# A change to a kernel

A Trainium2 kernel in raw Bass. Each change is traced through the code before it is run; then its result is given, and at the end why.

## The inputs

From the reference program:

~~~python
kernel_name = 'mk_gnn_resnorm_d4_gnn_r16_d8a6ab'
~~~

The reference program's inputs, by name, type and shape:

~~~text
x: float32 [6250, 128]
src: int32 [206250]
dst: int32 [206250]
edge_attr_50: float32 [206250, 50]
edge_type_16: int32 [206250]
edge_weight: float32 [206250]
node_type_8: int32 [6250]
L0_gnn_W: float32 [128, 128]
L0_gnn_att_src: float32 [4, 32]
L0_gnn_att_dst: float32 [4, 32]
L0_gnn_gat_bias: float32 [128]
L0_gnn_skip_W: float32 [128, 128]
L0_gnn_skip_b: float32 [128]
L0_gnn_ln_g: float32 [128]
L0_gnn_ln_b: float32 [128]
L1_gnn_Wlin: float32 [128, 128]
L1_gnn_blin: float32 [128]
L1_gnn_gamma: float32 [128]
L1_gnn_beta: float32 [128]
L1_gnn_Wg: float32 [128, 128]
L1_gnn_bg: float32 [128]
L2_gnn_type_emb: float32 [8, 128]
L2_gnn_Wk: float32 [256, 128]
L2_gnn_Wq: float32 [256, 128]
L2_gnn_Wv: float32 [256, 128]
L2_gnn_rel_scale: float32 [16, 8]
L2_gnn_Wo: float32 [128, 128]
L2_gnn_bo: float32 [128]
L2_gnn_Wskip: float32 [256, 128]
L2_gnn_gamma: float32 [128]
L2_gnn_beta: float32 [128]
L3_gnn_mlp_w1: float32 [128, 50]
L3_gnn_mlp_b1: float32 [128]
L3_gnn_mlp_w2: float32 [128, 128]
L3_gnn_mlp_b2: float32 [128]
L3_gnn_lin1_w: float32 [128, 128]
L3_gnn_lin2_w: float32 [128, 128]
L3_gnn_lin2_b: float32 [128]
L3_gnn_lin_w: float32 [128, 128]
L3_gnn_lin_b: float32 [128]
~~~

## The kernel

This version passes the check below. Parts that the changes do not touch are left out, as marked.

~~~python
from contextlib import ExitStack
import numpy as np
import concourse.bass as bass
from concourse import mybir
F32 = mybir.dt.float32
BF16 = mybir.dt.bfloat16
I32 = mybir.dt.int32
U32 = mybir.dt.uint32
ALU = mybir.AluOpType
ACT = mybir.ActivationFunctionType
AX = mybir.AxisListType
P = 128
N = 6250
E = 206250
KT = 4
SLOTS = 4
ROUND = KT * SLOTS
NR = -(-E // (P * ROUND))
T = NR * ROUND
EP = T * P
CT = 10
PARTS = 2
PT = CT // PARTS
PN = PT * P
QN = PN // 2
CN = CT * P
NC = -(-(N + P) // CN)
NP = NC * CN
NT = NP // P
# ... lines 30 to 32 left out
H0, C0 = 4, 32
H2, C2 = 8, 16
ROW0 = P + 2 * H0
TP = -(-T // P)
Z0 = 2 * H0 + 1
QR = ROUND * H0
# ... lines 39 to 44 stand in the diff
SP_CAP = 20.0
TW = 6470
class Steps:
    def __init__(self, engine, sem, base=0):
        self.engine, self.sem, self.base, self.n = engine, sem, base, 0
    def mark(self, ins):
        ins.then_inc(self.sem, 1)
        self.n += 1
    def settle(self):
        self.engine.wait_ge(self.sem, self.base + self.n)
    def link(self, ins):
        self.mark(ins)
        self.settle()
class Arena:
    def __init__(self, tensor, lo, hi):
        self.t, self.at, self.hi = tensor, lo, hi
    def take(self, *dims, parts=P, dtype=F32):
        n = int(np.prod(dims))
        words = n if dtype in (F32, I32, U32) else -(-n // 2)
        v = self.t[0:parts, self.at:self.at + words]
        self.at += words
        assert self.at <= self.hi, (self.at, self.hi)
        if dtype != F32:
            v = v.bitcast(dtype)
# ... lines 69 to 72 left out
def over(ap, *shape):
    while len(ap.shape) < len(shape):
        ap = ap.unsqueeze(len(ap.shape))
    return ap.to_broadcast(list(shape))
def build(nc, a, out):
    ctx = ExitStack()
    with ctx:
# ... lines 80 to 82 left out
        def sem(name):
            layer_sems.append(nc.alloc_semaphore(name=name))
            return layer_sems[-1]
        passed = {e: nc.alloc_semaphore(name=f"passed_{e}") for e in ("sync", "gpsimd", "scalar", "vector", "tensor")}
        def met(engine):
            name = {nc.sync: "sync", nc.gpsimd: "gpsimd", nc.scalar: "scalar", nc.vector: "vector", nc.tensor: "tensor"}[engine]
            engine.sem_inc(passed[name], 1)
# ... lines 90 to 93 left out
        def sems(name, n=SLOTS):
            return [sem(f"{name}{b}") for b in range(n)]
# ... lines 96 to 100 left out
        kv_d = scratch("hgt_kv_table", (NP, 2 * P))
        q_d = scratch("hgt_q_table", (NP, P))
# ... lines 103 to 106 left out
        xT = sb("xT", [P, NP])
        xn = sb("xn", [P, NT, P])
        AC = sb("AC", [P, T * 2 * H0])
        PM = sb("PM", [P, T * H2])
        TMP = sb("TMP", [P, TW])
# ... lines 112 to 115 left out
        iota_p = sb("iota_p", [P, 1])
        ident = sb("ident", [P, P])
# ... lines 118 to 120 left out
        dinv = sb("dinv", [P, NT])
        degs = sb("degs", [P, 3, NT])
        deg, dgc, dgw = degs[:, 0, :], degs[:, 1, :], degs[:, 2, :]
        WA = sb("WA", [P, 3 * P])
        WB = sb("WB", [P, 5 * P])
        rows = sb("rows", [P, 3 * P])
        cols = sb("cols", [P, 16])
        typ = sb("typ", [P, 5 * P])
# ... lines 129 to 133 left out
        PS = [ctx.enter_context(nc.psum_tensor(f"ps{i}", [P, 2, 512], F32)) for i in range(4)]
        def psv(i, *dims, parts=P):
            v = PS[i][0:parts, :, :].rearrange("p a b -> p (a b)")
            n = int(np.prod(dims))
            names = "abcd"[:len(dims)]
            v = v[:, 0:n]
            return v if len(dims) == 1 else v.rearrange(
                f"p ({' '.join(names)}) -> p {' '.join(names)}", **dict(zip(names, dims)))
# ... lines 142 to 144 left out
        acc1 = AC[:, 0:NP]
        hkeep = AC[:, NP:2 * NP].rearrange("p (t f) -> p t f", f=P)
        def table_rows(d, c, width):
            return d[bass.ds(c * CN, CN), 0:width].rearrange("(t p) f -> p t f", p=P)
# ... lines 149 to 156 left out
        c0, v0, w_ready, rows_ready, brk_done, mm, evac, st0 = (sem("start_consts"), sem("start_dve"), sem("start_w_ready"), sem("start_rows_ready"),
            sem("start_breaks"), sem("start_h"), sem("start_h_copied"), sem("start_stores"))
        A = Arena(TMP, 0, TW)
# ... lines 160 to 180 left out
        A = Arena(AC, 0, T * 2 * H0)
# ... lines 182 to 190 left out
        with nc.Block() as block:
            @block.sync
            def _(sp):
# ... lines 194 to 203 left out
                lo = 0
                for hi in STORED:
# ... lines 206 to 208 left out
                    lo = hi
# ... lines 210 to 254 left out
            def _(pe):
                pe.wait_ge(w_ready, 1)
                for n in range(GROUPS):
                    for t in group_tiles(n):
                        if t % CT == 0:
                            pe.wait_ge(ld_x[t // CT], 16)
                        if t == n * GROUP and n >= 8:
                            pe.wait_ge(evac, n - 7)
                        m = nc.tensor.matmul(group_bank(n)[:, t % GROUP * ROW0:(t % GROUP + 1) * ROW0], xT[:, t * P:(t + 1) * P], W_ext, start=True, stop=True)
                    m.then_inc(mm, 1)
# ... lines 265 to 327 left out
        def newton(dve, s, r, v, w):
            s.link(dve.tensor_tensor(w, r, r, ALU.mult))
            s.link(dve.tensor_tensor(w, w, v, ALU.mult))
            s.link(dve.tensor_scalar(w, w, -0.5, 1.5, ALU.mult, ALU.add))
            s.link(dve.tensor_tensor(r, r, w, ALU.mult))
        def rstd_act(act, ln_done, vr, rs, var_ready, rstd_ready, count, extra=0):
            act.wait_ge(var_ready, count + 1)
            nc.scalar.activation(rs, vr, ACT.Ln).then_inc(ln_done, 1)
            act.wait_ge(ln_done, count + 1 + extra)
            nc.scalar.activation(rs, rs, ACT.Exp, scale=-0.5).then_inc(rstd_ready, 1)
# ... lines 338 to 380 left out
        A = Arena(PM, T, T * H2)
# ... lines 382 to 388 left out
        A = Arena(TMP, 0, TW)
# ... lines 390 to 428 left out
        with nc.Block() as block:
# ... lines 430 to 482 left out
            def _(pe):
                pe.sem_inc(agg, AHEAD)
                pe.sem_inc(ad_mm, 2)
                def program(narrow):
# ... lines 487 to 502 left out
                    def sums(i, b, par):
# ... lines 504 to 509 left out
                        for k in range(KT):
                            o, row_ = oh[:, b, k, :], g[:, par, b * KT + k, :]
                            bank, c, start, stop = sum_place(narrow, b, k)
# ... lines 513 to 586 left out
            def _(dve):
# ... lines 588 to 601 left out
                def program(narrow):
                    def add_half(i, h):
                        at = acc2[:, :, bass.ds(first_node(dve, i * ROUND), P)]
# ... lines 605 to 611 left out
                    def rescale_first(i):
                        at = acc2[:, :, bass.ds(first_node(dve, i * ROUND), P)]
# ... lines 614 to 688 left out
        ld, staged, mm, read, used, fs, acts, vrdy, rrdy, lnd, xt, xc = (sem("gat_end_loads"), sem("gat_end_staged"), sem("gat_end_products"),
            sem("gat_end_read"), sem("gat_end_used"), sem("gat_end_dve"), sem("gat_end_exp"), sem("gat_end_var"), sem("gat_end_rstd"),
            sem("gat_end_ln"), sem("gat_end_x_t"), sem("gat_end_x_copied"))
        A = Arena(PM, 0, T * H2)
        rb = A.take(4, P)
        bsum = A.take(P)
        xs = A.take(CN)
        ac = A.take(CN)
# ... lines 697 to 701 left out
        sm, vr, rs = A.take(CT), A.take(CT), A.take(CT)
        def residual_out(dve, s, t, q, sm, vr, rs, vrdy, rrdy, c, per, j, xnew):
            s.link(dve.tensor_tensor(t, t, xn[:, bass.ds(c * CT, CT), :], ALU.add))
            layer_norm(dve, s, t, q, sm, vr, rs, vrdy, rrdy, c * per + j)
            met(dve)
            s.link(dve.tensor_copy(xn[:, bass.ds(c * CT, CT), :], t))
        def part(j):
            return slice(j * PT, (j + 1) * PT)
        def transpose_x(pe, t, banks, xt):
            for j in range(PARTS):
                for k in range(PT):
                    m = nc.tensor.transpose(psv(banks[j], PT, P)[:, k, :], t[:, j * PT + k, :], ident[:, :])
                m.then_inc(xt, 1)
        def keep_x(act, c, banks, xt, xc):
            for j in range(PARTS):
                act.wait_ge(xt, PARTS * c + j + 1)
                met(act)
                nc.scalar.copy(xT[:, bass.ds(c * CN + j * PN, PN)], psv(banks[j], PN)).then_inc(xc, 1)
        with nc.Block() as block:
            @block.sync
            def _(sp):
                for j, n_ in enumerate(("L0_gnn_gat_bias", "L0_gnn_skip_b", "L0_gnn_ln_g", "L0_gnn_ln_b")):
                    sp.dma_start(rb[:, j, :], row_bc(n_)).then_inc(ld, 16)
                sp.wait_ge(ld, 64)
# ... lines 726 to 770 left out
            def _(dve):
# ... lines 772 to 774 left out
                per = 60
                with dve.Fori(0, NC) as c:
# ... lines 777 to 790 left out
                    for j in range(PARTS):
                        tj = t[:, part(j), :]
                        dve.wait_ge(mm, 7 * c + 3 + 3 * j)
                        if j == 0:
                            dve.wait_ge(xc, PARTS * (c + 1))
# ... lines 796 to 809 left out
                    dve.sem_inc(fs, per - s.n)
                    dve.sem_inc(used, 1)
        layer_ends()
        ld, staged, mm, lin, bs, bact, used, stored, row_free = (sem("gcn_loads"), sem("gcn_staged"), sem("gcn_products"), sem("gcn_linear"),
            sem("gcn_dve"), sem("gcn_act"), sem("gcn_used"), sem("gcn_stored"), sem("gcn_row_free"))
        A = Arena(TMP, 0, TW)
        ys = A.take(CN)
        hrow = A.take(CT, P)
        A = Arena(PM, 0, T * H2)
        x1 = A.take(NP)
        sq = A.take(N)
        with nc.Block() as block:
            @block.sync
            def _(sp):
                for j, n_ in enumerate(("L1_gnn_Wlin_T", "L1_gnn_Wg_T")):
                    sp.dma_start(WA[:, j * P:(j + 1) * P], a[n_]).then_inc(ld, 16)
                for j, n_ in enumerate(("L1_gnn_blin", "L1_gnn_gamma", "L1_gnn_beta")):
                    sp.dma_start(cols[:, j:j + 1], col_in(n_)).then_inc(ld, 16)
                sp.sem_inc(row_free, 1)
                with sp.Fori(0, NC) as c:
                    sp.wait_ge(used, c + 2)
                    met(sp)
                    sp.dma_start(table_rows(tab1_d, c, P), hrow).then_inc(stored, 16)
                    sp.wait_ge(stored, 16 * (c + 1))
                    sp.sem_inc(row_free, 1)
            @block.tensor
            def _(pe):
                pe.wait_ge(ld, 80)
                with pe.Fori(0, NC) as c:
                    for j in range(PARTS):
                        pe.wait_ge(lin, PARTS * c + j + 1)
# ... lines 841 to 843 left out
                with pe.Fori(0, NC) as c:
                    pe.wait_ge(staged, c + 1)
                    pe.wait_ge(used, c + 1)
# ... lines 847 to 850 left out
            def _(act):
                act.sem_inc(lin, PARTS)
                act.wait_ge(ld, 80)
                with act.Fori(0, NC) as c:
                    for j in range(PARTS):
                        act.wait_ge(mm, PARTS * c + j + 1)
                        met(act)
                        nc.scalar.activation(x1[:, bass.ds(c * CN + j * PN, PN)].rearrange("p (a b) -> p a b", a=2), PS[j][:, :, 0:QN],
                                             ACT.Identity, bias=cols[:, 0:1]).then_inc(lin, 1)
                act.wait_ge(bs, 3)
                nc.scalar.activation(sq, x1[:, 0:N], ACT.Square, accum_out=cols[:, 4:5]).then_inc(bact, 1)
                act.wait_ge(bs, 5)
                nc.scalar.activation(cols[:, 6:7], cols[:, 5:6], ACT.Ln).then_inc(bact, 1)
                nc.scalar.activation(dinv[:, :], deg, ACT.Ln).then_inc(bact, 1)
                act.wait_ge(bact, 3)
                nc.scalar.activation(cols[:, 6:7], cols[:, 6:7], ACT.Exp, scale=-0.5).then_inc(bact, 1)
                nc.scalar.activation(dinv[:, :], dinv[:, :], ACT.Exp, scale=-0.5).then_inc(bact, 1)
                act.wait_ge(bs, 16)
                with act.Fori(0, NC) as c:
                    act.wait_ge(mm, PARTS * NC + c)
                    met(act)
                    nc.scalar.copy(ys, x1[:, bass.ds(c * CN, CN)]).then_inc(staged, 1)
            @block.vector
            def _(dve):
                s = Steps(dve, bs)
                dve.wait_ge(lin, PARTS * (NC + 1))
                s.link(dve.tensor_reduce(cols[:, 3:4], x1[:, 0:N], AX.X, ALU.add))
                s.link(dve.tensor_scalar(cols[:, 3:4], cols[:, 3:4], -1.0 / N, None, ALU.mult))
                s.link(dve.tensor_scalar(x1, x1, cols[:, 3:4], None, ALU.add))
                dve.wait_ge(bact, 1)
                s.link(dve.tensor_scalar(cols[:, 5:6], cols[:, 4:5], 1.0 / N, BN_EPS, ALU.mult, ALU.add))
                s.link(dve.tensor_copy(dgc, deg))
                dve.wait_ge(bact, 5)
                newton(dve, s, cols[:, 6:7], cols[:, 5:6], cols[:, 7:8])
                newton(dve, s, dinv[:, :], dgc, dgw)
                s.link(dve.tensor_tensor(cols[:, 6:7], cols[:, 6:7], cols[:, 1:2], ALU.mult))
                s.link(dve.tensor_scalar(x1, x1, cols[:, 6:7], cols[:, 2:3], ALU.mult, ALU.add))
                s.link(dve.scalar_tensor_tensor(x1, x1, 0.01, x1, ALU.mult, ALU.max))
                assert s.n == 16
                dve.sem_inc(used, 1)
                with dve.Fori(0, NC) as c:
                    s = Steps(dve, bs, PARTS * c + 16)
                    dve.wait_ge(mm, PARTS * NC + c + 1)
                    dve.wait_ge(row_free, c + 1)
                    for j in range(PARTS):
                        s.link(dve.tensor_tensor(hrow[:, part(j), :], psv(2 + j, PT, P), over(dinv[:, bass.ds(c * CT + j * PT, PT)], P, PT, P), ALU.mult))
                    met(dve)
                    dve.tensor_copy(hkeep[:, bass.ds(c * CT, CT), :], hrow).then_inc(used, 1)
        idx_ready, gath, oh_done, agg, acc_step = sems("gcn_idx"), sems("gcn_gathered"), sem("gcn_onehot"), sem("gcn_sums"), sem("gcn_added")
        ty_ready, ty_done, rel_mm, rel_kept, rel_stored = (sems("gcn_edge_types", 2), sem("gcn_type_onehot"), sem("gcn_rel_product"), sem("gcn_rel_kept"),
                                                           sems("gcn_rel_stored", 2))
        A = Arena(TMP, 0, TW)
        idx = A.take(SLOTS, KT, dtype=U32)
        g = A.take(SLOTS, KT, P)
# ... lines 905 to 910 stand in the diff
        rel_ps = [PS[2][:, j, 0:KT * H2].rearrange("p (k h) -> p k h", h=H2) for j in range(2)]
        with nc.Block() as block:
            @block.sync
            def _(sp):
                def load_idx(i, b):
                    sp.dma_start(idx[:, b, :], a["src_et"][:, bass.ds((i * SLOTS + b) * KT, KT)]).then_inc(idx_ready[b], 16)
                def load_types(i, h):
                    sp.dma_start(types[:, 2 * h:2 * h + 2, :].rearrange("p b e -> p (b e)"),
                                 a["rel_row"][0, bass.ds((i * 2 + h) * HALF * P, HALF * P)].partition_broadcast(NREL)).then_inc(ty_ready[h], 16)
                for b in range(SLOTS):
# ... lines 921 to 926 stand in the diff
                        met(sp)
                        load_idx(i + 1, b)
                        if b % 2:
                            sp.wait_ge(ty_done, i * SLOTS + b + 1)
                            met(sp)
                            load_types(i + 1, b // 2)
            @block.gpsimd
            def _(pool):
                with pool.Fori(0, NR) as i:
                    for b in range(SLOTS):
                        pool.wait_ge(idx_ready[b], 16 * (i + 1))
                        pool.wait_ge(agg, i * SLOTS + b + 1)
                        met(pool)
                        for k in range(KT):
                            pool.indirect_dma_start(
                                out=g[:, b, k, :], out_offset=None, in_=tab1_d,
                                in_offset=bass.IndirectOffsetOnAxis(ap=idx[:, b, k:k + 1], axis=0)).then_inc(gath[b], 16)
# ... lines 944 to 949 stand in the diff
                            n = i * SLOTS + b
                            pe.wait_ge(ty_done, n + 1)
                            pe.wait_ge(rel_kept, n + 1)
                            for k in range(KT):
                                m = nc.tensor.matmul(rel_ps[b % 2][:, k, :], oh16[:, b % 2, k * P:(k + 1) * P], rel, start=True, stop=True)
# ... lines 955 to 958 left out
                            for k in range(KT):
                                bank, c, start, stop = sum_place(narrow, b, k)
                                m = nc.tensor.matmul(PS[bank][:, 0, c:c + P], g[:, b, k, :], oh[:, b % 2, k, :], start=start, stop=stop)
# ... lines 962 to 964 left out
            def _(act):
                act.sem_inc(rel_kept, 2)
                def round_(j, i, par, last):
                    act.wait_ge(rel_stored[par], 16 * j + 16)
                    for b in range(SLOTS):
                        act.wait_ge(rel_mm, i * SLOTS + b + 2)
                        met(act)
                        nc.scalar.copy(relw[:, par, b * KT:(b + 1) * KT, :], rel_ps[b % 2]).then_inc(rel_kept, 1)
                    act.wait_ge(rel_kept, i * SLOTS + SLOTS + 2)
                    met(act)
                    act.dma_start(rel_d[:, bass.ds(i * ROUND * H2, ROUND * H2)], relw[:, par, :, :].rearrange("p t h -> p (t h)")).then_inc(rel_stored[par], 16)
                act.dma_start(rel_d[:, T * H2:(T + ROUND) * H2], ones[:, 0:ROUND * H2]).then_inc(rel_stored[1], 16)
# ... lines 977 to 981 left out
            def _(dve):
                def prepare(n, b):
                    dve.wait_ge(agg, n + 3)
                    dve.tensor_tensor(oh[:, b % 2, :, :], iota_ps.unsqueeze(1).to_broadcast([P, KT, P]),
                                      over(lr[:, bass.ds(n * KT, KT)], P, KT, P), ALU.is_equal).then_inc(oh_done, 1)
                def edge_types(i, b, n):
                    dve.wait_ge(ty_ready[b // 2], 16 * (i + 1))
                    dve.wait_ge(rel_mm, n + 1)
                    dve.tensor_tensor(oh16[:, b % 2, :], types[:, b, :], iota_pp[0:NREL, :].to_broadcast([NREL, KT * P]), ALU.is_equal).then_inc(ty_done, 1)
                def program(narrow):
                    def round_(i, last):
                        for b in range(SLOTS):
# ... lines 994 to 1000 left out
                            accumulate(dve, acc_step, agg, SLOTS, i, b, narrow, lambda first: AC[:, bass.ds(first, P)],
                                       lambda bank, c: PS[bank][:, 0, c:c + P])
                    dve.wait_ge(ty_ready[0], 16)
                    dve.tensor_tensor(oh16[:, 0, :], types[:, 0, :], iota_pp[0:NREL, :].to_broadcast([NREL, KT * P]), ALU.is_equal).then_inc(ty_done, 1)
                    prepare(0, 0)
# ... lines 1006 to 1158 stand in the diff
                                                              sem("hgt_scored"))
        q_mm, top_mm, top, weighed, node_copied, turned, rescaled = (sem("hgt_q_product"), sem("hgt_top_product"), sem("hgt_top"), sem("hgt_weights"),
                                                                     sem("hgt_by_node"), sem("hgt_turned"), sem("hgt_wide_rescaled"))
        padded, ref_kept = sem("hgt_padded"), sem("hgt_reference_kept")
        A = Arena(PM, 0, T * H2)
        g = A.take(2, ROUND, KVW)
        oh = A.take(SLOTS, KT, P)
        lrb = A.take(SLOTS, KT * P)
        A = Arena(TMP, 0, TW)
        idx = A.take(2, ROUND, dtype=U32)
# ... lines 1169 to 1172 left out
        relw = A.take(2, ROUND, H2)
        dot = A.take(ROUND, H2)
        sc = A.take(ROUND, H2)
        best = A.take(1)
        fac = A.take(1)
        best_row = A.take(1, parts=1)
        pair = A.take(2, 2, parts=1)
        q_ps = [PS[0][:, j, :].rearrange("p (k f) -> p k f", f=P) for j in range(2)]
        sums_ps = PS[1][:, 0, 0:P + H2]
        wts = PS[1][:, 1, 0:ROUND * H2].rearrange("p (t h) -> p t h", h=H2)
# ... lines 1183 to 1186 left out
        with nc.Block() as block:
            @block.sync
            def _(sp):
                def load_idx(i, par):
                    sp.dma_start(idx[:, par, :], a["src_et"][:, bass.ds(i * ROUND, ROUND)]).then_inc(idx_ready[par], 16)
                def load_rel(i, par):
                    sp.dma_start(relw[:, par, :, :].rearrange(flat_q), rel_d[:, bass.ds(i * ROUND * H2, ROUND * H2)]).then_inc(rel_ready[par], 16)
                def program(narrow):
                    def load_rows(i, h):
                        sp.dma_start(lrb[:, 2 * h:2 * h + 2, :].rearrange("p b e -> p (b e)"),
                                     lrow_d[0, bass.ds((i * 2 + h) * HALF * P, HALF * P)].partition_broadcast(P)).then_inc(lr_ready[h], 16)
# ... lines 1198 to 1237 left out
            def _(pe):
                pe.sem_inc(agg, AHEAD)
                def program(narrow):
# ... lines 1241 to 1249 left out
                    def sums(i, b, par):
# ... lines 1251 to 1318 left out
            def _(dve):
# ... lines 1320 to 1343 left out
                def program(narrow):
                    def add_half(i, h):
                        at = acc2[:, :, bass.ds(first_node(dve, i * ROUND), P)]
# ... lines 1347 to 1349 left out
                        part_ = PS[2][:, h, 0:2 * P].rearrange("p (a n) -> p a n", a=2)
# ... lines 1351 to 1357 left out
                    def wide_sums(i, par):
                        at = acc2[:, :, bass.ds(first_node(dve, i * ROUND), P)]
# ... lines 1360 to 1445 left out
        ld, tld, staged, mm, used, fs, acts, vrdy, rrdy, lnd, xt, xc = (sem("hgt_end_loads"), sem("hgt_end_types"), sem("hgt_end_staged"),
            sem("hgt_end_products"), sem("hgt_end_used"), sem("hgt_end_dve"), sem("hgt_end_exp"), sem("hgt_end_var"), sem("hgt_end_rstd"),
            sem("hgt_end_ln"), sem("hgt_end_x_t"), sem("hgt_end_x_copied"))
        A = Arena(PM, 0, T * H2)
        rb = A.take(3, P)
        xs = A.take(CN)
        ac = A.take(CN)
# ... lines 1453 to 1458 left out
        nt8 = A.take(CN, parts=NTYPE, dtype=I32)
        oh8 = A.take(CN, parts=NTYPE)
        sm, vr, rs = A.take(CT), A.take(CT), A.take(CT)
        with nc.Block() as block:
            @block.sync
            def _(sp):
                for j, n_ in enumerate(("L2_gnn_bo", "L2_gnn_gamma", "L2_gnn_beta")):
                    sp.dma_start(rb[:, j, :], row_bc(n_)).then_inc(ld, 16)
                with sp.Fori(0, NC) as c:
                    sp.dma_start(nt8, a["type_row"][0, bass.ds(c * CN, CN)].partition_broadcast(NTYPE)).then_inc(tld, 16)
                    sp.wait_ge(used, c + 1)
                    met(sp)
                sp.wait_ge(ld, 48)
# ... lines 1472 to 1489 left out
            def _(pe):
                pe.sem_inc(mm, 1)
                with pe.Fori(0, NC) as c:
# ... lines 1493 to 1498 left out
                    for k in range(CT):
                        w = slice(k * P, (k + 1) * P)
                        ps = psv(2 + k // PT, PT, P)[:, k % PT, :]
# ... lines 1502 to 1508 left out
            def _(dve):
# ... lines 1510 to 1519 left out
                per = 60
# ... lines 1521 to 1549 left out
        ld, cd, ca, bt = sem("sch_loads"), sem("sch_dve"), sem("sch_sin"), sem("sch_bias")
        A = Arena(PM, 0, T * H2)
# ... lines 1552 to 1561 left out
        with nc.Block() as block:
            @block.sync
            def _(sp):
                for dst_, src_ in ((lin1, a["L3_gnn_lin1_w_T"]), (w1, a["L3_gnn_mlp_w1_T"]), (w2, a["L3_gnn_mlp_w2_T"]), (lin2, a["L3_gnn_lin2_w_T"]),
                                   (linw, a["L3_gnn_lin_w_T"]), (cw, a["w_et"]), (b1, col_in("L3_gnn_mlp_b1")), (l2b, col_in("L3_gnn_lin2_b")),
                                   (brow, a["L3_gnn_mlp_b2"].rearrange("(o f) -> o f", o=1))):
                    sp.dma_start(dst_, src_).then_inc(ld, 16)
                sp.wait_ge(ld, 144)
            @block.tensor
            def _(pe):
                pe.wait_ge(ld, 144)
                nc.tensor.matmul(PS[0][0:1, 0, 0:P], ones[:, 0:1], w2, start=True, stop=True).then_inc(bt, 1)
            @block.vector
            def _(dve):
# ... lines 1576 to 1593 left out
                for j in range(3):
                    part = bsplit[32 * j:32 * j + 1, :].rearrange("p (k f) -> p k f", f=P)
# ... lines 1596 to 1599 left out
            def _(act):
                act.wait_ge(cd, 7)
                nc.scalar.activation(wq, wq, ACT.Sin).then_inc(ca, 1)
        staged, mm, evac, stored, row_free = sem("sch_staged"), sem("sch_products"), sem("sch_copied"), sem("sch_stored"), sem("sch_row_free")
        A = Arena(TMP, 0, TW)
        xs = A.take(CN)
# ... lines 1606 to 1608 left out
            def _(sp):
                sp.sem_inc(row_free, 1)
                with sp.Fori(0, NC) as c:
                    sp.wait_ge(evac, PARTS * (c + 1))
                    met(sp)
                    sp.dma_start(table_rows(tab3_d, c, P), hrow).then_inc(stored, 16)
                    sp.wait_ge(stored, 16 * (c + 1))
                    sp.sem_inc(row_free, 1)
            @block.scalar
            def _(act):
                with act.Fori(0, NC) as c:
                    act.wait_ge(mm, c + 1)
                    met(act)
                    nc.scalar.copy(xs, xT[:, bass.ds(c * CN, CN)]).then_inc(staged, 1)
                    act.wait_ge(mm, c + 2)
                    act.wait_ge(row_free, c + 1)
                    for j in range(PARTS):
                        nc.scalar.copy(hrow[:, part(j), :], psv(j, PT, P)).then_inc(evac, 1)
            @block.tensor
            def _(pe):
                pe.sem_inc(mm, 1)
                with pe.Fori(0, NC) as c:
                    pe.wait_ge(staged, c + 1)
                    for k in range(CT):
                        m = nc.tensor.matmul(psv(k // PT, PT, P)[:, k % PT, :], xs[:, k * P:(k + 1) * P], lin1, start=True, stop=True)
                    m.then_inc(mm, 1)
# ... lines 1635 to 1637 left out
        A = Arena(PM, after_cw, T * H2)
# ... lines 1639 to 1643 left out
        A = Arena(TMP, 0, TW)
# ... lines 1645 to 1650 left out
        with nc.Block() as block:
# ... lines 1652 to 1669 left out
            def _(pool):
                with pool.Fori(0, NR) as i:
                    for b in range(SLOTS):
                        pool.wait_ge(idx_ready[b], 16 * (i + 1))
                        pool.wait_ge(msg_done, i * SLOTS + b + 1)
                        met(pool)
                        for k in range(KT):
                            pool.indirect_dma_start(
                                out=g[:, b, k, :], out_offset=None, in_=tab3_d,
                                in_offset=bass.IndirectOffsetOnAxis(ap=idx[:, b, k:k + 1], axis=0)).then_inc(gath[b], 16)
            @block.tensor
            def _(pe):
# ... lines 1682 to 1685 left out
                def filters_out(b, n):
# ... lines 1687 to 1689 left out
                    for k in range(KT):
                        m = nc.tensor.matmul(wb[b % 2][:, k, :], soft[:, b % 2, k * P:(k + 1) * P], w2, start=False, stop=(k == KT - 1),
                                             skip_group_check=True)
                    m.then_inc(w_mm, 1)
                def sums(i, b, n, narrow):
# ... lines 1695 to 1697 left out
                    for k in range(KT):
                        bank, c, start, stop = sum_place(narrow, b, k)
# ... lines 1700 to 1730 left out
            def _(dve):
# ... lines 1732 to 1735 left out
                def messages(i, b, n):
# ... lines 1737 to 1740 left out
                    for k in range(KT):
                        t_ = bass.ds(n * KT + k, 1)
# ... lines 1743 to 1766 left out
        ld, mm, used, fs, acts, vrdy, rrdy, lnd, z_act, st = (sem("sch_end_loads"), sem("sch_end_products"), sem("sch_end_used"), sem("sch_end_dve"),
            sem("sch_end_soft"), sem("sch_end_var"), sem("sch_end_rstd"), sem("sch_end_ln"), sem("sch_end_log"), sem("sch_end_stored"))
        A = Arena(TMP, 0, TW)
# ... lines 1770 to 1773 left out
        sm, vr, rs = A.take(CT), A.take(CT), A.take(CT)
        lb = A.take(P)
        with nc.Block() as block:
            @block.sync
            def _(sp):
                sp.dma_start(lb, row_bc("L3_gnn_lin_b")).then_inc(ld, 16)
                with sp.Fori(0, NC) as c:
                    sp.wait_ge(used, c + 1)
                    met(sp)
                    sp.dma_start(table_rows(out, c, P), xn[:, bass.ds(c * CT, CT), :]).then_inc(st, 16)
                sp.wait_ge(st, 16 * NC)
# ... lines 1785 to 1797 left out
            def _(act):
                with act.Fori(0, NC) as c:
                    s = Steps(act, z_act, 4 * c)
                    act.wait_ge(mm, 2 * c + 1)
                    for j in range(PARTS):
                        s.link(nc.scalar.activation(e_[:, j, :, :], PS[j][:, :, 0:QN], ACT.Relu, bias=cap2, scale=-1.0))
                    s.link(nc.scalar.activation(e_, e_, ACT.Exp, bias=capc, scale=-1.0))
                    s.link(nc.scalar.activation(e_, e_, ACT.Ln, bias=1.0))
                    rstd_act(act, lnd, vr, rs, vrdy, rrdy, c)
            @block.vector
            def _(dve):
                dve.wait_ge(ld, 16)
                dve.sem_inc(acts, 1)
                per = 40
# ... lines 1812 to 1834 left out
    def edges(v, fill, shift=0):
# ... lines 1836 to 1872 left out
~~~

## The check

Each version is built for the chip and then run in the instruction-level simulator with its race detector on. The run must end, and the outputs must be finite and agree with the reference within bounds. A version can fail by a data race, a semaphore race, a deadlock, NaN or inf, wrong values, a read of memory that it has not written, or a refusal by the build. The simulator fills memory that was never written with NaN and refuses most reads of bytes that still belong to an earlier tile.

## Change 1, to the kernel above

~~~diff
--- before.py
+++ after.py
@@ -39,6 +39,7 @@
 GW = P + Z0
 KVW = 2 * P + H2
 NTYPE, NREL, NG = 8, 16, 50
+TY = 64 + NTYPE
 BIG = 1e30
 LN_EPS, BN_EPS, SM_EPS = 1e-5, 1e-5, 1e-16
 LN2 = float(np.log(2.0))
@@ -905,6 +906,13 @@
         oh = A.take(2, KT, P)
         A = Arena(PM, 0, T * H2)
         types = A.take(SLOTS, KT * P, parts=NREL, dtype=I32)
+        hp_ld, tr_ld, hp_mm, hp = sem("hgt_prep_loads"), sem("hgt_prep_type_rows"), sem("hgt_prep_type"), sem("hgt_prep_dve")
+        emb_T, T8s = cols[:, 0:NTYPE], rows[0:NTYPE, 0:P]
+        T8b = WA[0:TY, 0:3 * P // 2].bitcast(BF16)
+        tyrow = PM[0:TY, 3328:3328 + NP].bitcast(I32)
+        oh8b = PM[0:TY, 3328 + NP:3328 + NP + NP // 2].bitcast(BF16)
+        t8, t8b = TMP[0:NTYPE, 4000:4000 + 3 * P], TMP[0:NTYPE, 4000 + 3 * P:4000 + 6 * P]
+        type_of = cols[0:TY, NTYPE:NTYPE + 1]
         oh16 = A.take(2, KT * P, parts=NREL)
         relw = A.take(2, ROUND, H2)
         iota_ps, iota_pp = PS[3][:, 1, 0:P], PS[3][:, 1, P:P + 1]
@@ -921,6 +929,14 @@
                     load_idx(0, b)
                 for h in range(2):
                     load_types(0, h)
+                for j, n_ in enumerate(("L2_gnn_Wk", "L2_gnn_Wv", "L2_gnn_Wq", "L2_gnn_Wskip")):
+                    sp.dma_start(WB[:, j * P:(j + 1) * P], a[n_][0:P, :]).then_inc(hp_ld, 16)
+                    sp.dma_start(typ[:, j * P:(j + 1) * P], a[n_][P:2 * P, :]).then_inc(hp_ld, 16)
+                sp.dma_start(WB[:, 4 * P:5 * P], a["L2_gnn_Wo"]).then_inc(hp_ld, 16)
+                sp.dma_start(emb_T, a["L2_gnn_type_emb_T"]).then_inc(hp_ld, 16)
+                sp.wait_ge(hp, 4)
+                for j in range(3):
+                    sp.dma_start(tyrow[32 * j:32 * j + NTYPE, :], a["type_row"][0].partition_broadcast(NTYPE)).then_inc(tr_ld, 16)
                 with sp.Fori(0, NR - 1) as i:
                     for b in range(SLOTS):
                         sp.wait_ge(gath[b], 16 * KT * (i + 1))
@@ -944,6 +960,8 @@
             @block.tensor
             def _(pe):
                 pe.sem_inc(agg, SLOTS)
+                pe.wait_ge(hp_ld, 160)
+                nc.tensor.matmul(PS[3][0:NTYPE, 0, :], emb_T, typ[:, 0:4 * P], start=True, stop=True).then_inc(hp_mm, 1)
                 def program(narrow):
                     with pe.Fori(0, NR) as i:
                         for b in range(SLOTS):
@@ -1006,153 +1024,228 @@
                     with dve.Fori(0, NR - 1) as i:
                         round_(i, False)
                     round_(NR - 1, True)
+                def type_rows():
+                    s = Steps(dve, hp, 4)
+                    s.mark(dve.tensor_copy(type_of[0:NTYPE, :], iota_p[0:NTYPE, :]))
+                    for j in range(1, 3):
+                        s.mark(dve.tensor_copy(type_of[32 * j:32 * j + NTYPE, :], iota_p[0:NTYPE, :]))
+                    dve.wait_ge(hp_mm, 1)
+                    s.mark(dve.tensor_copy(T8s, PS[3][0:NTYPE, 0, 3 * P:4 * P]))
+                    s.link(dve.tensor_copy(t8, PS[3][0:NTYPE, 0, 0:3 * P]))
+                    for j in range(3):
+                        part_ = T8b[32 * j:32 * j + NTYPE, :]
+                        s.link(dve.tensor_copy(part_, t8))
+                        if j < 2:
+                            s.link(dve.tensor_copy(t8b, part_))
+                            s.link(dve.tensor_tensor(t8, t8, t8b, ALU.subtract))
+                    dve.wait_ge(tr_ld, 48)
+                    s.link(dve.tensor_scalar(oh8b, tyrow, type_of, None, ALU.is_equal))
+                dve.memset(tyrow, 0).then_inc(hp, 1)
+                dve.memset(type_of, -1.0).then_inc(hp, 1)
+                dve.memset(T8b, 0.0).then_inc(hp, 1)
+                dve.sem_inc(hp, 1)
+                dve.wait_ge(hp, 4)
                 dve.memset(acc1, 0.0).then_inc(acc_step, 1)
                 dve.tensor_copy(iota_ps, iota_f[:, :]).then_inc(acc_step, 1)
                 dve.tensor_copy(iota_pp, iota_p[:, :]).then_inc(acc_step, 1)
                 dve.wait_ge(acc_step, 3)
                 dve.sem_inc(acc_step, 5)
                 dve.sem_inc(rel_mm, 1)
+                type_rows()
                 either(dve, program)
-        ld, staged, mm, used, fs, acts, vrdy, rrdy, lnd, xt, xc = (sem("gcn_end_loads"), sem("gcn_end_staged"), sem("gcn_end_products"), sem("gcn_end_used"),
-            sem("gcn_end_dve"), sem("gcn_end_exp"), sem("gcn_end_var"), sem("gcn_end_rstd"), sem("gcn_end_ln"), sem("gcn_end_x_t"), sem("gcn_end_x_copied"))
+        GROUPS4 = -(-NT // KT)
+        BATCHES = ((0, 4), (4, 8), (8, GROUPS4))
+        def tiles_of(n):
+            return range(n * KT, min((n + 1) * KT, NT))
+        def tiles_in(batch):
+            return range(batch[0] * KT, min(batch[1] * KT, NT))
+        def span_of(batch):
+            return slice(batch[0] * KT, min(batch[1] * KT, NT))
+        def group_ps(bank, n):
+            return PS[bank // 2][:, bank % 2, 0:len(tiles_of(n)) * P].rearrange("p (k f) -> p k f", f=P)
+        def variance(dve, s, st, w, at):
+            me, mo = st[:, at, 1], st[:, at, 4]
+            s.mark(dve.tensor_tensor(w["diff"][:, at], me, mo, ALU.subtract))
+            s.mark(dve.scalar_tensor_tensor(w["var"][:, at], st[:, at, 2], P * LN_EPS, st[:, at, 5], ALU.add, ALU.add))
+            s.mark(dve.tensor_tensor(w["mean2"][:, at], me, mo, ALU.add))
+            s.settle()
+            s.link(dve.scalar_tensor_tensor(w["diff"][:, at], w["diff"][:, at], 0.25, w["diff"][:, at], ALU.mult, ALU.mult))
+            s.link(dve.scalar_tensor_tensor(w["var"][:, at], w["var"][:, at], 1.0 / P, w["diff"][:, at], ALU.mult, ALU.add))
+        def scale_and_shift(dve, s, w, at):
+            newton(dve, s, w["rstd"][:, at], w["var"][:, at], w["diff"][:, at])
+            s.link(dve.scalar_tensor_tensor(w["shift"][:, at], w["mean2"][:, at], -0.5, w["rstd"][:, at], ALU.mult, ALU.mult))
+        ld, acc_t, t_read, top_ready, logs, lse_ready, var_ready, rstd_ready, rstd_ln, scaled = (
+            sem("gcn_end_loads"), sem("gcn_end_acc_t"), sem("gcn_end_acc_read"), sem("gcn_end_max"), sem("gcn_end_logs"), sem("gcn_end_exps"),
+            sem("gcn_end_var"), sem("gcn_end_rstd"), sem("gcn_end_rstd_ln"), sem("gcn_end_scaled"))
+        normed, x_t, x_copied, kvq_mm, ev_act, ev_dve, stored, fs = (sem("gcn_end_x"), sem("gcn_end_x_t"), sem("gcn_end_x_copied"), sem("hgt_products"),
+            sem("hgt_copied_act"), sem("hgt_copied_dve"), sems("hgt_stored", 3), sem("gcn_end_dve"))
         A = Arena(TMP, 0, TW)
-        ac = A.take(CN)
-        t = A.take(CT, P)
-        q = A.take(CT, P)
-        sm, vr, rs, ls = A.take(CT), A.take(CT), A.take(CT), A.take(CT)
+        kvq = A.take(3, KT, 3 * P)
+        st = A.take(NT, 6)
+        w = {k: A.take(NT) for k in ("diff", "var", "mean2", "rstd", "shift")}
+        mx, nmx, sums, lse = A.take(NT), A.take(NT), A.take(NT), A.take(NT)
         bg = A.take(P)
+        t = PM[:, 0:NP].rearrange("p (t f) -> p t f", f=P)
+        junk = acc1.rearrange("p (t f) -> p t f", f=P)
+        def by_act(n):
+            return n < BATCHES[0][1] * KT or n % 2 == 0
+        ACT_TILES = [n for n in range(NT) if by_act(n)]
+        DVE_TILES = [n for n in range(NT) if not by_act(n)]
+        def copied(engine, upto):
+            acts, dves = sum(n < upto for n in ACT_TILES), sum(n < upto for n in DVE_TILES)
+            if acts:
+                engine.wait_ge(ev_act, acts)
+            if dves:
+                engine.wait_ge(ev_dve, dves)
         with nc.Block() as block:
             @block.sync
             def _(sp):
                 sp.dma_start(bg, row_bc("L1_gnn_bg")).then_inc(ld, 16)
+                for n in range(GROUPS4):
+                    lo, hi = tiles_of(n)[0], tiles_of(n)[-1] + 1
+                    copied(sp, hi)
+                    met(sp)
+                    rows_ = kvq[:, n % 3, 0:hi - lo, :]
+                    sp.dma_start(kv_d[lo * P:hi * P, :].rearrange("(t p) f -> p t f", p=P), rows_[:, :, 0:2 * P]).then_inc(stored[n % 3], 16)
+                    sp.dma_start(q_d[lo * P:hi * P, :].rearrange("(t p) f -> p t f", p=P), rows_[:, :, 2 * P:3 * P]).then_inc(stored[n % 3], 16)
+                for j in range(3):
+                    sp.wait_ge(stored[j], 32 * len(range(j, GROUPS4, 3)))
                 sp.wait_ge(ld, 16)
+            @block.tensor
+            def _(pe):
+                def turn_sums(batch):
+                    for n in range(*batch):
+                        if n >= 2:
+                            pe.wait_ge(t_read, n - 1)
+                        for k, t_ in enumerate(tiles_of(n)):
+                            m = nc.tensor.transpose(group_ps(n % 2, n)[:, k, :], AC[:, t_ * P:(t_ + 1) * P], ident[:, :])
+                        m.then_inc(acc_t, 1)
+                def turn_x(n):
+                    pe.wait_ge(normed, tiles_of(n)[-1] + 1)
+                    if n >= 2:
+                        pe.wait_ge(x_copied, n - 1)
+                    for k, t_ in enumerate(tiles_of(n)):
+                        m = nc.tensor.transpose(group_ps(2 + n % 2, n)[:, k, :], xn[:, t_, :], ident[:, :])
+                    m.then_inc(x_t, 1)
+                def products(n):
+                    pe.wait_ge(x_copied, n + 1)
+                    for t_ in tiles_of(n):
+                        if t_ >= 4:
+                            copied(pe, t_ - 3)
+                        ps = PS[2 + t_ % 4 // 2][:, t_ % 2, 0:3 * P]
+                        nc.tensor.matmul(ps, xT[:, t_ * P:(t_ + 1) * P], WB[:, 0:3 * P], start=True, stop=False, skip_group_check=True)
+                        nc.tensor.matmul(ps, oh8b[:, t_ * P:(t_ + 1) * P], T8b, start=False, stop=True, skip_group_check=True).then_inc(kvq_mm, 1)
+                for batch in BATCHES:
+                    turn_sums(batch)
+                for lo, hi in BATCHES:
+                    turn_x(lo)
+                    for n in range(lo, hi):
+                        if n + 1 < hi:
+                            turn_x(n + 1)
+                        products(n)
             @block.scalar
             def _(act):
-                with act.Fori(0, NC) as c:
-                    act.wait_ge(mm, c + 1)
-                    met(act)
-                    nc.scalar.copy(ac, AC[:, bass.ds(c * CN, CN)]).then_inc(staged, 1)
-                    act.wait_ge(acts, 4 * c + 1)
-                    nc.scalar.activation(q, t, ACT.Exp).then_inc(acts, 1)
-                    act.wait_ge(acts, 4 * c + 3)
-                    nc.scalar.activation(ls, ls, ACT.Ln).then_inc(acts, 1)
-                    rstd_act(act, lnd, vr, rs, vrdy, rrdy, c)
-                    keep_x(act, c, (2, 3), xt, xc)
-            @block.tensor
-            def _(pe):
-                pe.sem_inc(mm, 1)
-                pe.sem_inc(xc, PARTS)
-                with pe.Fori(0, NC) as c:
-                    pe.wait_ge(staged, c + 1)
-                    for k in range(CT):
-                        m = nc.tensor.transpose(psv(k // PT, PT, P)[:, k % PT, :], ac[:, k * P:(k + 1) * P], ident[:, :])
-                    m.then_inc(mm, 1)
-                    pe.wait_ge(used, c + 1)
-                    pe.wait_ge(xc, PARTS * (c + 1))
-                    transpose_x(pe, t, (2, 3), xt)
+                def exps(j):
+                    act.wait_ge(top_ready, j + 1)
+                    for t_ in tiles_in(BATCHES[j]):
+                        m = nc.scalar.activation(junk[:, t_, :], t[:, t_, :], ACT.Exp, bias=nmx[:, t_:t_ + 1], accum_out=sums[:, t_:t_ + 1])
+                    m.then_inc(logs, 1)
+                    act.wait_ge(logs, 2 * j + 1)
+                    at = span_of(BATCHES[j])
+                    nc.scalar.activation(sums[:, at], sums[:, at], ACT.Ln).then_inc(logs, 1)
+                def rstds(j):
+                    at = span_of(BATCHES[j])
+                    act.wait_ge(var_ready, j + 1)
+                    nc.scalar.activation(w["rstd"][:, at], w["var"][:, at], ACT.Ln).then_inc(rstd_ln, 1)
+                    act.wait_ge(rstd_ln, j + 1)
+                    nc.scalar.activation(w["rstd"][:, at], w["rstd"][:, at], ACT.Exp, scale=-0.5).then_inc(rstd_ready, 1)
+                def norm(j):
+                    act.wait_ge(scaled, j + 1)
+                    for t_ in tiles_in(BATCHES[j]):
+                        nc.scalar.activation(xn[:, t_, :], t[:, t_, :], ACT.Identity, scale=w["rstd"][:, t_:t_ + 1], bias=w["shift"][:, t_:t_ + 1]).then_inc(normed, 1)
+                def keep_x(n):
+                    act.wait_ge(x_t, n + 1)
+                    lo, hi = tiles_of(n)[0] * P, (tiles_of(n)[-1] + 1) * P
+                    nc.scalar.copy(xT[:, lo:hi].rearrange("p (k f) -> p k f", f=P), group_ps(2 + n % 2, n)).then_inc(x_copied, 1)
+                def copies(n):
+                    for t_ in tiles_of(n):
+                        if by_act(t_):
+                            if t_ == tiles_of(n)[0] and n >= 3:
+                                act.wait_ge(stored[n % 3], 32 * (n // 3))
+                            act.wait_ge(kvq_mm, t_ + 1)
+                            nc.scalar.copy(kvq[:, n % 3, t_ % KT, :], PS[2 + t_ % 4 // 2][:, t_ % 2, 0:3 * P]).then_inc(ev_act, 1)
+                def finish(lo, hi):
+                    keep_x(lo)
+                    for n in range(lo, hi):
+                        if n + 1 < hi:
+                            keep_x(n + 1)
+                        copies(n)
+                exps(0)
+                exps(1)
+                rstds(0)
+                norm(0)
+                finish(*BATCHES[0])
+                exps(2)
+                rstds(1)
+                norm(1)
+                finish(*BATCHES[1])
+                rstds(2)
+                norm(2)
+                finish(*BATCHES[2])
             @block.vector
             def _(dve):
+                s = Steps(dve, fs)
+                def logits(j):
+                    for n in range(*BATCHES[j]):
+                        at = slice(tiles_of(n)[0], tiles_of(n)[-1] + 1)
+                        dve.wait_ge(acc_t, n + 1)
+                        s.link(dve.tensor_tensor(t[:, at, :], group_ps(n % 2, n), hkeep[:, at, :], ALU.add))
+                        dve.sem_inc(t_read, 1)
+                        for t_ in tiles_of(n):
+                            s.mark(dve.scalar_tensor_tensor(t[:, t_, :], t[:, t_, :], dinv[:, t_:t_ + 1], bg, ALU.mult, ALU.add))
+                        s.settle()
+                        s.mark(dve.tensor_reduce(mx[:, at], t[:, at, :], AX.X, ALU.max))
+                    s.settle()
+                    at = span_of(BATCHES[j])
+                    s.link(dve.tensor_scalar(nmx[:, at], mx[:, at], -1.0, None, ALU.mult))
+                    dve.sem_inc(top_ready, 1)
+                def residual(j):
+                    at = span_of(BATCHES[j])
+                    dve.wait_ge(logs, 2 * j + 2)
+                    s.link(dve.tensor_tensor(lse[:, at], sums[:, at], mx[:, at], ALU.add))
+                    for t_ in tiles_in(BATCHES[j]):
+                        s.mark(dve.scalar_tensor_tensor(t[:, t_, :], t[:, t_, :], lse[:, t_:t_ + 1], xn[:, t_, :], ALU.subtract, ALU.add))
+                    s.settle()
+                    for t_ in tiles_in(BATCHES[j]):
+                        s.mark(dve.bn_stats(out=st[:, t_, :], in_=t[:, t_, :]))
+                    s.settle()
+                    variance(dve, s, st, w, at)
+                    dve.sem_inc(var_ready, 1)
+                def scales(j):
+                    dve.wait_ge(rstd_ready, j + 1)
+                    scale_and_shift(dve, s, w, span_of(BATCHES[j]))
+                    dve.sem_inc(scaled, 1)
+                def copies(j):
+                    for t_ in tiles_in(BATCHES[j]):
+                        if not by_act(t_):
+                            n = t_ // KT
+                            if t_ % KT == 1 and n >= 3:
+                                dve.wait_ge(stored[n % 3], 32 * (n // 3))
+                            dve.wait_ge(kvq_mm, t_ + 1)
+                            dve.tensor_copy(kvq[:, n % 3, t_ % KT, :], PS[2 + t_ % 4 // 2][:, t_ % 2, 0:3 * P]).then_inc(ev_dve, 1)
                 dve.wait_ge(ld, 16)
-                per = 30
-                with dve.Fori(0, NC) as c:
-                    s = Steps(dve, fs, c * per)
-                    dve.wait_ge(mm, c + 2)
-                    dve.wait_ge(xc, PARTS * (c + 1))
-                    for j in range(PARTS):
-                        s.link(dve.tensor_tensor(t[:, part(j), :], psv(j, PT, P), hkeep[:, bass.ds(c * CT + j * PT, PT), :], ALU.add))
-                    s.link(dve.tensor_tensor(t, t, over(dinv[:, bass.ds(c * CT, CT)], P, CT, P), ALU.mult))
-                    s.link(dve.tensor_tensor(t, t, bg.unsqueeze(1).to_broadcast([P, CT, P]), ALU.add))
-                    s.link(dve.tensor_reduce(sm, t, AX.X, ALU.max))
-                    s.link(dve.tensor_tensor(t, t, over(sm, P, CT, P), ALU.subtract))
-                    dve.sem_inc(acts, 1)
-                    dve.wait_ge(acts, 4 * c + 2)
-                    s.link(dve.tensor_reduce(ls, q, AX.X, ALU.add))
-                    dve.sem_inc(acts, 1)
-                    dve.wait_ge(acts, 4 * c + 4)
-                    s.link(dve.tensor_tensor(t, t, over(ls, P, CT, P), ALU.subtract))
-                    residual_out(dve, s, t, q, sm, vr, rs, vrdy, rrdy, c, 1, 0, xn)
-                    dve.sem_inc(fs, per - s.n)
-                    dve.sem_inc(used, 1)
+                logits(0)
+                logits(1)
+                residual(0)
+                logits(2)
+                scales(0)
+                residual(1)
+                scales(1)
+                residual(2)
+                copies(1)
+                scales(2)
+                copies(2)
         layer_ends()
-        ld, ts, td = sem("hgt_prep_loads"), sem("hgt_prep_type"), sem("hgt_prep_dve")
-        T8kvq, T8s = WA[0:NTYPE, 0:3 * P], rows[0:NTYPE, 0:P]
-        embT = TMP[:, 0:NTYPE]
-        names = ("L2_gnn_Wk", "L2_gnn_Wv", "L2_gnn_Wq", "L2_gnn_Wskip")
-        with nc.Block() as block:
-            @block.sync
-            def _(sp):
-                for j, n_ in enumerate(names):
-                    sp.dma_start(WB[:, j * P:(j + 1) * P], a[n_][0:P, :]).then_inc(ld, 16)
-                    sp.dma_start(typ[:, j * P:(j + 1) * P], a[n_][P:2 * P, :]).then_inc(ld, 16)
-                sp.dma_start(WB[:, 4 * P:5 * P], a["L2_gnn_Wo"]).then_inc(ld, 16)
-                sp.dma_start(embT, a["L2_gnn_type_emb_T"]).then_inc(ld, 16)
-                sp.wait_ge(ld, 16 * 10)
-            @block.tensor
-            def _(pe):
-                pe.wait_ge(ld, 16 * 10)
-                nc.tensor.matmul(PS[0][0:NTYPE, 0, :], embT, typ[:, 0:4 * P], start=True, stop=True).then_inc(ts, 1)
-            @block.vector
-            def _(dve):
-                dve.wait_ge(ts, 1)
-                s = Steps(dve, td)
-                s.link(dve.tensor_copy(T8kvq, PS[0][0:NTYPE, 0, 0:3 * P]))
-                s.link(dve.tensor_copy(T8s, PS[0][0:NTYPE, 0, 3 * P:4 * P]))
-        tld, staged, mm, evac, ohd, stored, row_free = (sem("hgt_type_loads"), sem("hgt_staged"), sem("hgt_products"), sem("hgt_copied"),
-            sem("hgt_type_onehot"), sem("hgt_stored"), sem("hgt_row_free"))
-        A = Arena(TMP, 0, TW)
-        xs = A.take(CN)
-        nt8 = A.take(CN, parts=NTYPE, dtype=I32)
-        oh8 = A.take(CN, parts=NTYPE)
-        kvq = Arena(PM, 0, T * H2).take(CT, 3 * P)
-        pairs = CT // 2
-        def load_types(sp, c, tld):
-            sp.dma_start(nt8, a["type_row"][0, bass.ds(c * CN, CN)].partition_broadcast(NTYPE)).then_inc(tld, 16)
-        with nc.Block() as block:
-            @block.sync
-            def _(sp):
-                sp.sem_inc(row_free, 1)
-                with sp.Fori(0, NC) as c:
-                    sp.wait_ge(row_free, c + 1)
-                    met(sp)
-                    load_types(sp, c, tld)
-                    sp.wait_ge(evac, pairs * (c + 2) - 1)
-                    met(sp)
-                    sp.dma_start(table_rows(kv_d, c, 2 * P), kvq[:, :, 0:2 * P]).then_inc(stored, 16)
-                    sp.dma_start(table_rows(q_d, c, P), kvq[:, :, 2 * P:3 * P]).then_inc(stored, 16)
-                    sp.wait_ge(stored, 32 * (c + 1))
-                    sp.sem_inc(row_free, 1)
-            @block.vector
-            def _(dve):
-                with dve.Fori(0, NC) as c:
-                    dve.wait_ge(tld, 16 * (c + 1))
-                    dve.wait_ge(mm, pairs * c + 1)
-                    dve.tensor_scalar(oh8, nt8, iota_p[0:NTYPE, 0:1], None, ALU.is_equal).then_inc(ohd, 1)
-            @block.scalar
-            def _(act):
-                act.sem_inc(evac, pairs - 1)
-                with act.Fori(0, NC) as c:
-                    act.wait_ge(mm, pairs * c + 1)
-                    met(act)
-                    nc.scalar.copy(xs, xT[:, bass.ds(c * CN, CN)]).then_inc(staged, 1)
-                    act.wait_ge(row_free, c + 1)
-                    met(act)
-                    for j in range(pairs):
-                        act.wait_ge(mm, pairs * c + j + 2)
-                        nc.scalar.copy(kvq[:, 2 * j:2 * j + 2, :], PS[j % 4][:, :, 0:3 * P]).then_inc(evac, 1)
-            @block.tensor
-            def _(pe):
-                pe.sem_inc(mm, 1)
-                with pe.Fori(0, NC) as c:
-                    pe.wait_ge(staged, c + 1)
-                    pe.wait_ge(ohd, c + 1)
-                    for k in range(CT):
-                        if k in (0, 8):
-                            pe.wait_ge(evac, pairs * c + pairs - 1 + k // 8)
-                        ps = PS[k // 2 % 4][:, k % 2, 0:3 * P]
-                        nc.tensor.matmul(ps, xs[:, k * P:(k + 1) * P], WB[:, 0:3 * P], start=True, stop=False)
-                        m = nc.tensor.matmul(ps, oh8[:, k * P:(k + 1) * P], T8kvq, start=False, stop=True)
-                        if k % 2 == 1:
-                            m.then_inc(mm, 1)
         idx_ready, g_ready = sems("hgt_idx", 2), [sems(f"hgt_gathered{par}_") for par in range(2)]
         lr_ready, q_ready, rel_ready = sems("hgt_local_dst", 2), sems("hgt_q_rows", 2), sems("hgt_rel_rows", 2)
         ohT_done, oh_done, msg_done, agg, acc_step, scored = (sem("hgt_dst_onehot"), sem("hgt_onehot"), sem("hgt_messages"), sem("hgt_sums"), sem("hgt_added"),
~~~

### Trace

1. Hunks in diff order.
- `TY = 64 + NTYPE` = 72.
- Edge-block names: four semaphores (`hp_ld`, `tr_ld`, `hp_mm`, `hp`) and views of `cols`, `rows`, `WA`, `PM`, `TMP`.
- SP: ten weight loads, `sp.wait_ge(hp, 4)`, three `tyrow` loads.
- PE: one matmul into `PS[3][0:8, 0, :]`.
- DVE: memsets, then `type_rows()`.
- The gcn-end block is rewritten, unrolled over 13 groups in three batches, and takes over the k/v/q products and stores. The HGT prep and table blocks go.

2. Space. T = 101·16 = 1616, so `PM` and `AC` have 12928 words; NP = 6400, NT = 50. In `PM`, `types` takes 2048, `oh16` 1024 and `relw` 256, ending at 3328. `tyrow` is 3328..9728 and `oh8b` 9728..12928, which ends exactly at the edge. In `TMP`, `idx` 16 + `g` 2048 + `oh` 1024 = 3088, and `t8`/`t8b` occupy 4000..4768. `T8b` is 192 words of `WA`, 384 bf16 columns. `emb_T` is `cols` 0..8 and `type_of` column 8. No overlap among the printed views. Whether `rel` lies in `typ`, `WA` or `WB` is on a line left out.

3. Can `hp` be met early? Three memsets add one each and `dve.sem_inc(hp, 1)` one, so 4 needs all three memsets. `dve.wait_ge(hp, 4)` precedes every later increment, and `Steps(dve, hp, 4)` starts at that base. The SP's wait at 4 is thus met only by that set, and the `tyrow` DMAs follow the memset.

4. Counts. `hp_ld`: 8 + 1 + 1 = 10 DMAs, 160, as `pe.wait_ge(hp_ld, 160)` says. `tr_ld`: 3·16 = 48. SP waits only on DVE's memsets, PE only on SP's loads, DVE on `hp_mm` and `tr_ld`; no cycle before the loops.

5. `type_rows`. Partitions 0, 32 and 64 start quadrants. Single-source copies move partitions 0..8 to 32j; the subtract has `t8` and `t8b` both at 0. Each `s.link` settles before the next read. Three bf16 parts (first, remainder, remainder) carry the fp32 value. Are rows 8..31 and 40..63 of the 72 read unwritten by the matmul? `tyrow` there is 0 and `type_of` −1, so `oh8b` is 0, and `T8b` was memset to 0. All bytes are defined.

6. PSUM in the edge block. The type matmul uses `PS[3]` bank 0, `rel_ps` uses `PS[2]`, the iota views use `PS[3]` bank 1. `sum_place` is left out; whether sums use `PS[3][:, 0]` cannot be seen. `PS[2][:, 0]` being taken by `rel_ps` leaves 0 and 1 as the natural banks.

7. gcn-end `TMP`: 4608 + 300 + 250 + 200 + 128 = 5486, under 6470. `t` is `PM` 0..6400, over dead `tyrow` and clear of `oh8b`. `junk` is `acc1`: does `exps(j)` overwrite sums the PE still reads? `top_ready` j+1 comes after `logits(j)`, which waited `acc_t` n+1 for every group of the batch, so those transposes are done.

8. `turn_sums`: group n uses bank n%2, and `pe.wait_ge(t_read, n - 1)` at n = 2 asks for 1, group 0 read; at n = 12, 11, group 10 read. `t_read` is added after a settled add. Correct reuse.

9. ACT exps. Only the last activation of a batch increments `logs`, then `act.wait_ge(logs, 2 * j + 1)`. Does that cover the fifteen earlier `accum_out` columns? The Trainium skill's PSUM page calls the ScalarE queue strict FIFO and says engine-attached updates fire on completion. The last instruction's update therefore stands for the earlier ones. Values: batch 0 gives 1, 2; batch 1 gives 3, 4; batch 2 gives 5, 6. `residual(j)` asks 2, 4, 6.

10. Arithmetic. `t` = (sum + `hkeep`)·`dinv` + `bg`; `lse` = ln(sum) + max; `t` − `lse` + `xn`. With the mean/M2 halves in fields 1, 2, 4, 5, variance is (M2e + M2o)/128 + eps + (me − mo)²/4 and shift is −mean·rstd. The field layout of `bn_stats` is not printed; the formulas agree with the usual count/mean/M2 halves.

11. Batch order. DVE: logits 0, 1, residual 0, logits 2, scales 0, residual 1, scales 1, residual 2, copies 1, scales 2, copies 2. ACT `rstds(0)` needs residual 0; `norm(0)` needs scales 0, after `logits(2)`, which needs only PE sums. PE reaches `turn_x(0)` after group 12. `exps(2)` needs `logits(2)`, done; `residual(2)` needs `exps(2)`, which follows `finish(*BATCHES[0])`, all tiles below 16 being ACT's. `finish` of batch 1 needs DVE `copies(1)`, which is ahead of `scales(2)`. No cycle appears.

12. Products. PE at n = 0: turn 0, turn 1, products 0 (`x_copied` 1). At n = 1: turn 2 (`x_copied` 1), products 1, tile 4 waits `copied(pe, 1)`. ACT: keep 0, keep 1, copies 0, keep 2, copies 1. These interleave. Middle, t = 21: upto 18, `ev_act` 17, `ev_dve` 1, so tile 17 has left its bank. Last, t = 49: upto 46, tile 45 counted. Banks: sums in `PS[0]`, x in `PS[1]`, products in `PS[2]`/`PS[3]`; a tile has one bank and one reader.

13. Operands. The fp32 product opens with `start=True`, and the bf16 one (K = 72) accumulates into the same fp32 bank, completing in order. The DVE add has only one PSUM input.

14. Stores. `kvq` slot n%3 refills after `stored[n % 3]` reaches 32·(n//3): n = 3 asks 32, both DMAs of group 0; n = 12 asks 128, groups 0, 3, 6, 9. The first tile of a group is even, hence ACT's; DVE's first has t%4 = 1 and waits too. End: 160, 128, 128, 128 agrees with 5, 4, 4, 4 groups... corrected: three semaphores, 5, 4, 4, so 160, 128, 128.

15. Removed names. `T8s` keeps its name and bytes for the HGT end; `nt8` and `oh8` are taken again there. The new `keep_x` is local to the ACT function. Uses on hidden lines of `pairs` or `T8kvq` cannot be seen.

16. Weighing. No printed line leads to a fault. The riskiest access is `junk` over `acc1`, closed by `dve.wait_ge(acc_t, n + 1)` ahead of `top_ready`; next the single `logs` increment, closed by ScalarE's FIFO order. The remaining doubt is in unseen `sum_place`, `rel` and the `bn_stats` layout. The forecast is a pass.

Verdict before the run: it passes the check (chance of passing: 80 in 100).

### Result

The version passed the check. It also gave the right result on a Trainium2 chip.

## Why change 1 passed

A near version failed with a semaphore race:

~~~text
SemaphoreRace: PE (I-5697) waits for semaphore $132 hgt_prep_loads >= 160, which can be met by SP (I-5521) (incremented it to 16), SP (I-5522) (incremented it to 32), SP (I-5523) (incremented it to 48), SP (I-5524) (incremented it to 64), SP (I-5525) (incremented it to 80), SP (I-5526) (incremented it to 96), SP (I-5527) (incremented it to 112), SP (I-5528) (incremented it to 128), SP (I-5529) (incremented it to 144), SP (I-5530) (incremented it to 160) and also by SP (I-5524) (incremented it to 64), SP (I-5525) (incremented it to 80), SP (I-5526) (incremented it to 96), SP (I-5527) (incremented it to 112), SP (I-5528) (incremented it to 128), SP (I-5529) (incremented it to 144), SP (I-5530) [cut]
~~~

From that version to this one:

~~~diff
--- before.py
+++ after.py
@@ -907,5 +907,5 @@
         A = Arena(PM, 0, T * H2)
         types = A.take(SLOTS, KT * P, parts=NREL, dtype=I32)
-        hp_ld, hp_mm, hp = sem("hgt_prep_loads"), sem("hgt_prep_type"), sem("hgt_prep_dve")
+        hp_ld, tr_ld, hp_mm, hp = sem("hgt_prep_loads"), sem("hgt_prep_type_rows"), sem("hgt_prep_type"), sem("hgt_prep_dve")
         emb_T, T8s = cols[:, 0:NTYPE], rows[0:NTYPE, 0:P]
         T8b = WA[0:TY, 0:3 * P // 2].bitcast(BF16)
@@ -937,5 +937,5 @@
                 sp.wait_ge(hp, 4)
                 for j in range(3):
-                    sp.dma_start(tyrow[32 * j:32 * j + NTYPE, :], a["type_row"][0].partition_broadcast(NTYPE)).then_inc(hp_ld, 16)
+                    sp.dma_start(tyrow[32 * j:32 * j + NTYPE, :], a["type_row"][0].partition_broadcast(NTYPE)).then_inc(tr_ld, 16)
                 with sp.Fori(0, NR - 1) as i:
                     for b in range(SLOTS):
@@ -1039,5 +1039,5 @@
                             s.link(dve.tensor_copy(t8b, part_))
                             s.link(dve.tensor_tensor(t8, t8, t8b, ALU.subtract))
-                    dve.wait_ge(hp_ld, 208)
+                    dve.wait_ge(tr_ld, 48)
                     s.link(dve.tensor_scalar(oh8b, tyrow, type_of, None, ALU.is_equal))
                 dve.memset(tyrow, 0).then_inc(hp, 1)
~~~

The place most easily broken is PE's `pe.wait_ge(hp_ld, 160)`, which guards a matmul reading `emb_T` and `typ`. In this version only the ten weight and embedding DMAs raise `hp_ld`: 8 + 1 + 1, each by 16, so 160 needs all of them. The three `tyrow` loads raise `tr_ld`, and DVE asks `dve.wait_ge(tr_ld, 48)`, which is 3 · 16.

The near version put the `tyrow` loads on `hp_ld` too, making 13 increments, 208 in all. SP issues those loads after `sp.wait_ge(hp, 4)`, which waits for DVE memsets, not for the ten loads or for PE. So 160 could be made up with `tyrow` completions while an earlier weight load was still outstanding. The message says this: the wait can be met by I-5521 to I-5530, and also by a list that begins at I-5524. The end of that list is cut; that it goes on to the `tyrow` loads is likely, and the differing lines are exactly theirs.

The rule comes from the message, and the DMA skill page agrees: DMAs finish independently, and DMAs in flight that share a semaphore can fill each other's count. On a chip the near version could read stale weights (not run).

The trace in hindsight. Step 4 decides it, with 160 for ten DMAs and 48 for three, but it tests only totals and cycles. It never asks which increments can meet 160, the question the near version fails on. Step 3 asks that for `hp`, not for `hp_ld`.

Step 9 is false in "the fifteen earlier `accum_out` columns": batch 2 covers tiles 32 to 49, so seventeen precede its last; the argument stands. Step 14's "160, 128, 128, 128" has one entry too many and is corrected there to 160, 128, 128.

Steps 2, 6, 10 and 15 rest on unseen lines or a guess: where `rel` lies, `sum_place`, the `bn_stats` fields, hidden uses of removed names. The pass and the right chip result settle these for this kernel.

To carry over. When a change adds DMAs that are issued without waiting for earlier ones, check for each wait on their semaphore that no later DMA's increment can stand in for one the wait needs; a correct total is not enough.
